# A change to a kernel

A Trainium2 kernel in raw Bass. Each change is traced through the code before it is run; then its result is given, and at the end why.

## The inputs

From the reference program:

~~~python
kernel_name = 'mk_gnn_ffn_d2_gnn_r32_990f7c'
~~~

The reference program's inputs, by name, type and shape:

~~~text
x: float32 [3125, 256]
src: int32 [53125]
dst: int32 [53125]
edge_weight: float32 [53125]
L0_gnn_W1: float32 [256, 1024]
L0_gnn_b1: float32 [1024]
L0_gnn_gamma: float32 [1024]
L0_gnn_beta: float32 [1024]
L0_gnn_W2: float32 [1024, 256]
L0_gnn_b2: float32 [256]
L0_ffn_router_w: float32 [8, 256]
L0_ffn_w1: float32 [8, 256, 256]
L0_ffn_b1: float32 [8, 256]
L0_ffn_w2: float32 [8, 256, 256]
L0_ffn_b2: float32 [8, 256]
L1_gnn_W: float32 [256, 512]
L1_gnn_b: float32 [256]
L1_ffn_gate_w: float32 [256, 16]
L1_ffn_gate_b: float32 [16]
L1_ffn_w1: float32 [16, 256, 512]
L1_ffn_b1: float32 [16, 512]
L1_ffn_w2: float32 [16, 512, 256]
L1_ffn_b2: float32 [16, 256]
L1_ffn_gamma: float32 [256]
L1_ffn_beta: float32 [256]
~~~

## The kernel

This version passes the check below. Parts that the changes do not touch are left out, as marked.

~~~python
import concourse.bass as bass
from concourse import mybir
from contextlib import ExitStack
fp32 = mybir.dt.float32
i32 = mybir.dt.int32
u32 = mybir.dt.uint32
ALU = mybir.AluOpType
ACT = mybir.ActivationFunctionType
AX = mybir.AxisListType
ds = bass.ds
N = 3125
D = 256
NE = 53125
P = 125
T = N // P
DC = D // 128
# ... lines 17 to 19 left out
WIN = KS * 128
GROUP = 6
GROUPS = KS // GROUP
ROUNDS = -(-NE // WIN)
NE_PAD = 25 * WIN
NE_LEN = NE_PAD + ROUNDS * WIN
NO_NODE = 1 << 20
REGION = -(-N // 128) * 128 + 128
U = 5
# ... lines 29 to 31 left out
def gnn_moe(nc, x, src, dst, edge_weight, L0_gnn_W1, L0_gnn_b1, L0_gnn_gamma, L0_gnn_beta, L0_gnn_W2,
            L0_gnn_b2, L0_ffn_router_w, L0_ffn_w1, L0_ffn_b1, L0_ffn_w2, L0_ffn_b2, L1_gnn_W, L1_gnn_b,
# ... lines 34 to 39 left out
    with ctx:
# ... lines 41 to 44 left out
        def sem(name):
            s = nc.alloc_semaphore(f"{name}_{stage[0]}")
            stage_sems.append(s)
            return s
        def end_stage():
            nc.clear_and_free_semaphores(list(stage_sems))
            stage_sems.clear()
            stage[0] += 1
            nc.all_engine_barrier()
# ... lines 54 to 56 left out
        dst_pad = dram("dst_pad", [NE_LEN], i32)
        ew_pad = dram("ew_pad", [NE_LEN])
        xn_dram = dram("xn_dram", [N, D])
        slots_in = dram("slots_in", [max(E0, E1) * REGION, D])
        slots_out = dram("slots_out", [SLOTS, D])
        xres = sb("xres", [P, T, D])
        tok = sb("tok", [P, T, D])
        arena = sb("arena", [128, 32768])
        work = sb("work", [128, 4096])
        def view(t, at, dims, parts=128):
            size = 1
            for d in dims:
                size *= d
            flat = t[0:parts, at:at + size]
            names = "abcd"[:len(dims)]
            if len(dims) == 1:
                return flat
            return flat.rearrange(f"p ({' '.join(names)}) -> p {' '.join(names)}",
                                  **{n: d for n, d in zip(names, dims)})
        h1T = view(arena, 0, [HC, N])
        ROWS = HC * N
        rows = view(arena, ROWS, [KS, D + 1])
        masks = view(arena, ROWS + KS * (D + 1), [KS, P])
        x3 = view(arena, 16384, [T, D], P)
        w1g = view(work, 0, [DC, HID])
        bn6 = view(work, 2048, [HC, T, 6])
        hT = view(work, 3248, [2 * DC, P])
        w2g = view(arena, ROWS, [HC, D])
        b2g_bc = view(arena, ROWS + HC * D, [D])
        gb_bc = view(work, 2304, [D])
        wT = view(arena, 16384 + T * D, [2 * DC, D])
        wraw = view(arena, ROWS, [DC, 2 * D])
        ident = sb("ident", [128, 128])
        ones = sb("ones", [128, 128])
        before = sb("before", [P, P])
# ... lines 92 to 98 left out
        eps = sb("eps", [128, 1])
        pad_i = view(arena, 5120, [179], 25).bitcast(i32)
        pad_z = view(arena, 5376, [179], 25)
# ... lines 102 to 114 left out
        degree = sb("degree", [P, T])
        rdegree = sb("rdegree", [P, T])
        mean_v = sb("mean_v", [P, T])
        mv = sb("mv", [P, T, 2])
        st6 = sb("st6", [P, T, 6])
        rstd = sb("rstd", [P, T])
# ... lines 121 to 124 left out
        vec_rows = view(arena, 4352, [128], VROWS)
        vecs = sb("vecs", [128, VROWS])
        b1g, gam, bet = (vecs[:, i * HC:(i + 1) * HC] for i in range(3))
        EB0, EB1 = 3 * HC, 3 * HC + E0 * F0 // 128
        gateb_bc = sb("gateb_bc", [128, E1])
        router = view(arena, 4608, [D], E0)
        gateT = [sb("gateT0", [128, DC, E0]), sb("gateT1", [128, DC, E1])]
        g_col = sb("g_col", [128, DC])
        i_first = sb("i_first", [1, 1], i32)
# ... lines 134 to 140 stand in the diff
                n[0] += 1
                ins.then_inc(s, 1)
                eng.wait_ge(s, n[0])
            link.count = n
            return link
# ... lines 146 to 170 stand in the diff
                act.dma_start(vec_rows[HC:2 * HC, :], L0_gnn_gamma.rearrange("(m p) -> m p", p=128)).then_inc(s_w, 16)
                act.dma_start(vec_rows[2 * HC:3 * HC, :], L0_gnn_beta.rearrange("(m p) -> m p", p=128)).then_inc(s_w, 16)
                act.dma_start(vec_rows[EB0:EB1, :], L0_ffn_b1.rearrange("e (c p) -> (e c) p", p=128)).then_inc(s_w, 16)
                act.dma_start(vec_rows[EB1:VROWS, :], L1_ffn_b1.rearrange("e (c p) -> (e c) p", p=128)).then_inc(s_w, 16)
                act.dma_start(router[:, :], L0_ffn_router_w).then_inc(s_w, 16)
                act.dma_start(w1g, L0_gnn_W1.rearrange("(c p) h -> p c h", p=128)).then_inc(s_wg, 16)
# ... lines 177 to 185 stand in the diff
                pool.memset(ident[:, :], 0.0).then_inc(s_const, 1)
                pool.memset(ones[:, :], 1.0).then_inc(s_const, 1)
                pool.memset(before[:, :], 1.0).then_inc(s_const, 1)
                pool.memset(eps[:, :], LN_EPS).then_inc(s_const, 1)
                pool.iota(node_row[:, :], [[1, P]], base=0, channel_multiplier=0,
                          allow_small_or_imprecise_dtypes=True).then_inc(s_const, 1)
# ... lines 192 to 199 left out
                pool.memset(degree[:, :], 0.0).then_inc(s_const, 1)
                pool.wait_ge(s_const, 13)
                pool.affine_select(out=ident[:, :], in_=ident[:, :], compare_op=ALU.not_equal, fill=1.0,
# ... lines 203 to 205 left out
            @block.tensor
            def _(pe):
                pe.wait_ge(s_const, 15)
                pe.wait_ge(s_w, 16 * 6)
                nc.tensor.transpose(psum[0][:, 0:VROWS], vec_rows[:, :], ident[0:VROWS, 0:VROWS])
                for c in range(DC):
                    last = nc.tensor.transpose(psum[1][:, c * E0:(c + 1) * E0], router[:, c * 128:(c + 1) * 128], ident[0:E0, 0:E0])
                last.then_inc(s_tr, 1)
                pe.wait_ge(s_cnt, 1)
                nc.tensor.matmul(psum[4][0:1, 0:T + 2], ones[0:P, 0:1], cols, start=True, stop=True).then_inc(s_tr, 1)
            @block.vector
            def _(dve):
# ... lines 218 to 231 stand in the diff
                link(nc.vector.tensor_copy(table[:, :], psum[4][0:1, 0:T + 2]))
                link(nc.vector.memset(table[:, T:T + 1], float(NE)))
                link(nc.vector.tensor_tensor(gaps[:, :], table[:, 1:T + 1], table[:, 0:T], ALU.subtract))
                link(nc.vector.tensor_reduce(scal[:, 0:1], gaps[:, :], AX.X, ALU.max))
                link(nc.vector.tensor_scalar(scal[:, 0:1], scal[:, 0:1], float(WIN), None, ALU.is_gt))
                link(nc.vector.tensor_scalar(scal[:, 1:2], table[:, T + 1:T + 2], 0.0, None, ALU.is_gt))
                link(nc.vector.tensor_tensor(scal[:, 2:3], scal[:, 0:1], scal[:, 1:2], ALU.max))
# ... lines 239 to 274 stand in the diff
            s_row = [sem(f"s_row{layer}_{j}") for j in range(KS)]
            s_local = sem(f"s_local{layer}"); s_mask = sem(f"s_mask{layer}"); s_used = sem(f"s_used{layer}")
            s_sum = sem(f"s_sum{layer}"); s_kept = sem(f"s_kept{layer}"); s_t = sem(f"s_t{layer}")
            s_ht = sem(f"s_ht{layer}"); s_proj = sem(f"s_proj{layer}"); s_post = sem(f"s_post{layer}")
            s_f = sem(f"s_f{layer}"); s_one = sem(f"s_one{layer}")
            s_nop = sem(f"s_nop{layer}"); s_nop2 = sem(f"s_nop2{layer}"); s_tmp = sem(f"s_tmp{layer}")
# ... lines 281 to 288 left out
            with nc.Block() as block:
# ... lines 290 to 295 left out
                @block.sync
                def _(sp):
                    def body(r, g, t, w, rb):
                        sp.wait_ge(s_used, CREDIT + (g - U + 1) * GROUPS)
                        if weighted:
                            sp.sem_inc(s_nop2, 1)
                            sp.wait_ge(s_t, U + g - U + 1)
                        sp.sem_inc(s_nop2, 1)
                        at = sp.value_load(starts[0:1, ds(t, 1)], min_val=0, max_val=NE)
                        at = sp.snap(at + r * WIN)
                        for to, frm in ((meta_src, src_pad), (meta_dst, dst_pad), (meta_ew, ew_pad)):
                            sp.dma_start(to[:, w, :], frm[ds(at, WIN)].rearrange("(p j) -> p j", j=KS)).then_inc(s_meta[w], 16)
                        if weighted:
                            sp.dma_start(fbuf[:, w, :], xn_dram[ds(t * P, P), :]).then_inc(s_meta[w], 16)
                    windows(sp, body)
                @block.gpsimd
                def _(pool):
                    nc.gpsimd.memset(rows[:, :, D:D + 1], 1.0).then_inc(s_one, 1)
                    nc.gpsimd.memset(tok[:, :, :], 0.0).then_inc(s_one, 1) if weighted else None
                    def body(r, g, t, w, rb):
                        pool.wait_ge(s_meta[w], (rb + 1) * META)
                        pool.sem_inc(s_nop, 1)
                        for j in range(KS):
                            if j % GROUP == 0:
                                pool.wait_ge(s_used, CREDIT + (g - 1) * GROUPS + j // GROUP + 1)
                                pool.sem_inc(s_nop, 1)
                            nc.gpsimd.indirect_dma_start(
                                out=rows[:, j, 0:D], out_offset=None, in_=xn_dram[:, :],
                                in_offset=bass.IndirectOffsetOnAxis(ap=meta_src[:, w, j:j + 1], axis=0)).then_inc(s_row[j], 16)
                    windows(pool, body)
                @block.vector
                def _(dve):
# ... lines 328 to 331 left out
                    def body(r, g, t, w, rb):
                        dve.wait_ge(s_meta[w], (rb + 1) * META)
                        nc.vector.tensor_scalar(dst_local[:, w, :], meta_dst[:, w, :], node_base[:, ds(t, 1)], None,
                                                ALU.subtract).then_inc(s_local, 1)
                        dve.wait_ge(s_local, g + 1)
                        for j in range(KS):
                            if j % GROUP == 0:
                                dve.wait_ge(s_used, CREDIT + (g - 1) * GROUPS + j // GROUP + 1)
                            if weighted:
                                m = nc.vector.tensor_scalar(masks[:, j, :], node_row[:, :], dst_local[:, w, j:j + 1],
                                                            meta_ew[:, w, j:j + 1], ALU.is_equal, ALU.mult)
# ... lines 343 to 352 left out
                        nc.vector.tensor_tensor(summed[:, w % 2, 0:D], acc[0:P, 0:D], tok[:, ds(t, 1), :],
                                                ALU.add).then_inc(s_sum, 1)
                        if not weighted:
                            nc.vector.tensor_tensor(degree[:, ds(t, 1)], acc[0:P, D:D + 1], degree[:, ds(t, 1)],
                                                    ALU.add).then_inc(s_sum, 1)
                            for q in range(2):
                                dve.wait_ge(s_proj, 2 * g + q + 1)
                                nc.vector.tensor_tensor(
                                    h1T[:, 4 * q:4 * q + 4, ds(t * P, P)],
                                    psum[4 + q][:, 0:4 * P].rearrange("p (m n) -> p m n", m=4),
                                    b1g[:, 4 * q:4 * q + 4].unsqueeze(2).broadcast_to([128, 4, P]), ALU.add).then_inc(s_post, 1)
                            for m in range(HC):
                                if m % 4 == 0:
                                    dve.wait_ge(s_post, ONE + 2 * g + m // 4 + 1)
                                last = nc.vector.bn_stats(bn6[:, m, ds(t, 1), :], h1T[:, m, ds(t * P, P)])
                        else:
                            dve.wait_ge(s_sum, ONE + g + 1)
                            nc.vector.tensor_scalar(hm[:, w % 2, :], summed[:, w % 2, 0:D], rdegree[:, ds(t, 1)], None,
                                                    ALU.mult).then_inc(s_post, 1)
                            dve.wait_ge(s_proj, g + 1)
                            nc.vector.tensor_tensor(relu_in[:, w % 2, :], psum[4 + w % 2][0:P, 0:D], gb_bc[0:P, :],
                                                    ALU.add).then_inc(s_tmp, 1)
                            dve.wait_ge(s_tmp, ONE + g + 1)
                            nc.vector.scalar_tensor_tensor(x3[:, ds(t, 1), :], relu_in[:, w % 2:w % 2 + 1, :], 0.0,
                                                           xres[:, ds(t, 1), :], ALU.max, ALU.add)
                    windows(dve, body)
                @block.tensor
                def _(pe):
# ... lines 381 to 384 left out
                    def body(r, g, t, w, rb):
# ... lines 386 to 398 left out
                        if not weighted:
                            for c in range(DC):
                                last = nc.tensor.transpose(psum[2][:, c * P:(c + 1) * P], summed[:, w % 2, c * 128:(c + 1) * 128],
                                                           ident[0:P, 0:P])
                            last.then_inc(s_t, 1)
                            pe.wait_ge(s_ht, g + 1)
                            pe.wait_ge(s_post, ONE + 2 * g)
                            for q in range(2):
                                for m in range(4):
                                    for c in range(DC):
                                        last = nc.tensor.matmul(psum[4 + q][:, m * P:(m + 1) * P],
                                                                w1g[:, c, (4 * q + m) * 128:(4 * q + m + 1) * 128],
                                                                hT[:, c, :], start=(c == 0), stop=(c == DC - 1))
                                last.then_inc(s_proj, 1)
                        else:
                            pe.wait_ge(s_post, ONE + g + 1)
                            pe.wait_ge(s_meta[w], (rb + 1) * META)
                            for c in range(2 * DC):
                                frm = fbuf[:, w, c * 128:(c + 1) * 128] if c < DC else hm[:, w % 2, (c - DC) * 128:(c - DC + 1) * 128]
                                last = nc.tensor.transpose(psum[2][:, c * P:(c + 1) * P], frm, ident[0:P, 0:P])
                            last.then_inc(s_t, 1)
                            pe.wait_ge(s_ht, g + 1)
                            pe.wait_ge(s_tmp, ONE + (g - 1 if w >= 1 else g))
                            for c in range(2 * DC):
                                last = nc.tensor.matmul(psum[4 + w % 2][0:P, 0:D], hT[:, c, :], wT[:, c, :],
                                                        start=(c == 0), stop=(c == 2 * DC - 1))
                            last.then_inc(s_proj, 1)
                    windows(pe, body)
                @block.scalar
                def _(act):
                    if weighted:
                        first = act.value_load(i_first[0:1, 0:1], min_val=0, max_val=N - 1)
                        act.dma_start(g_col[:, :], xn_dram[ds(first, 1), :].rearrange("a (c p) -> p (a c)", p=128),
                                      allow_slow_non_contiguous=True).then_inc(s_f, 16)
                        act.wait_ge(s_f, 16)
                    act.sem_inc(s_kept, ONE)
                    def body(r, g, t, w, rb):
                        act.wait_ge(s_sum, ONE + (g + 1) * (1 if weighted else 2))
                        nc.scalar.copy(tok[:, ds(t, 1), :], summed[:, w % 2:w % 2 + 1, 0:D]).then_inc(s_kept, 1)
                        if not weighted:
                            act.wait_ge(s_t, g + 1 + TC)
                            nc.scalar.copy(hT[:, 0:DC, :], psum[2][:, 0:DC * P].rearrange("p (c n) -> p c n", c=DC)).then_inc(s_ht, 1)
                        else:
                            act.wait_ge(s_t, g + 1 + TC)
                            nc.scalar.copy(hT[:, 0:DC, :], psum[2][:, 0:DC * P].rearrange("p (c n) -> p c n", c=DC))
                            for c in range(DC):
                                a = nc.scalar.activation(hT[:, DC + c, :], psum[2][:, (DC + c) * P:(DC + c + 1) * P], ACT.Copy,
                                                         scale=g_col[:, c:c + 1])
                            a.then_inc(s_ht, 1)
                    windows(act, body)
        def dispatch(layer, E, F, w1, w2, softmax_first):
            NT = moe_tiles(E)
            FC = F // 128
            B = T // U
            first = layer == 0
# ... lines 454 to 475 left out
            s_w2 = sem("s_w2"); s_wl = sem("s_wl"); s_bn = sem("s_bn"); s_bns = sem("s_bns"); s_norm = sem("s_norm")
            s_y = sem("s_y"); s_ycopy = sem("s_ycopy"); s_x = sem("s_x"); s_st = sem("s_st"); s_var = sem("s_var")
            s_sq = sem("s_sq"); s_rs = sem("s_rs"); s_tok = sem("s_tok"); s_lt = sem("s_lt"); s_lc = sem("s_lc")
            s_lg = sem("s_lg"); s_lgr = sem("s_lgr"); s_both = sem("s_both"); s_rank = sem("s_rank"); s_rkr = sem("s_rkr")
            s_pos = sem("s_pos"); s_total = sem("s_total"); s_own = sem("s_own"); s_top = sem("s_top"); s_shift = sem("s_shift")
            s_ex = sem("s_ex"); s_sc = sem("s_sc"); s_pad = sem("s_pad"); s_padrow = sem("s_padrow"); s_cum = sem("s_cum")
            with nc.Block() as block:
                @block.sync
                def _(sp):
                    if first:
                        sp.dma_start(w2g, L0_gnn_W2.rearrange("(m p) d -> p m d", p=128)).then_inc(s_w2, 16)
                        sp.dma_start(b2g_bc, L0_gnn_b2.partition_broadcast(128)).then_inc(s_w2, 16)
                        sp.wait_ge(s_w2, 32)
                    for e in range(E):
                        sp.dma_start(w1s[:, e * DC * F:(e + 1) * DC * F].rearrange("p (c f) -> p c f", c=DC),
                                     w1[e].rearrange("(c p) f -> p c f", p=128)).then_inc(s_wl, 16)
                    if not first:
                        sp.wait_ge(s_x, T)
                    for e in range(early):
                        sp.dma_start(w2s[:, e * FC * D:(e + 1) * FC * D].rearrange("p (c d) -> p c d", c=FC),
                                     w2[e].rearrange("(c p) d -> p c d", p=128)).then_inc(s_wl, 16)
                    sp.wait_ge(s_wl, 16 * (E + early))
                    sp.wait_ge(s_padrow, 1)
                    for e in range(E):
                        row = sp.value_load(pad_row[0:1, e:e + 1], min_val=e * REGION, max_val=e * REGION + N)
                        sp.dma_start(slots_in[ds(row, 128), :], zero_rows[:, :]).then_inc(s_pad, 16)
                    sp.wait_ge(s_pad, 16 * E)
                @block.scalar
                def _(act):
# ... lines 505 to 518 left out
                    def roots(b):
                        act.wait_ge(s_var, (b + 1) * U)
                        nc.scalar.activation(mean_v[:, b * U:(b + 1) * U], mv[:, b * U:(b + 1) * U, 1], ACT.Sqrt,
                                             bias=eps[0:P, :]).then_inc(s_sq, 1)
# ... lines 523 to 545 left out
                def _(pool):
                    for t in range(T):
                        if t % U == 0:
                            pool.wait_ge(s_pos, t // U + 1)
                        for k in range(2):
                            nc.gpsimd.indirect_dma_start(
                                out=slots_in[:, :], out_offset=bass.IndirectOffsetOnAxis(ap=pos_in[:, t, k:k + 1], axis=0),
                                in_=tok[:, t, :], in_offset=None).then_inc(s_sc, 16)
                    pool.wait_ge(s_sc, 16 * 2 * T)
                @block.tensor
                def _(pe):
                    def product(t):
                        if t >= 2:
                            pe.wait_ge(s_ycopy, t - 1)
                        for m in range(HC):
                            if t % U == 0:
                                pe.wait_ge(s_norm, t // U * HC + m + 1)
                            last = nc.tensor.matmul(psum[t % 2][0:P, 0:D], h1T[:, m, t * P:(t + 1) * P], w2g[:, m, :],
                                                    start=(m == 0), stop=(m == HC - 1))
                        last.then_inc(s_y, 1)
                    def logits(t):
# ... lines 567 to 570 left out
                        for c in range(DC):
                            last = nc.tensor.matmul(psum[4 + b % 2][0:P, (t % U) * E:(t % U + 1) * E], tT[:, t % 4, c, :],
                                                    gateT[layer][:, c, :], start=(c == 0), stop=(c == DC - 1))
                        last.then_inc(s_lg, 1)
                    def transposes_and_logits(b):
                        for t in range(b * U, (b + 1) * U):
# ... lines 577 to 579 left out
                            for c in range(DC):
                                last = nc.tensor.transpose(psum[2 + t % 2][:, c * P:(c + 1) * P], tok[:, t, c * 128:(c + 1) * 128],
# ... lines 582 to 586 left out
                    def ranks(b):
# ... lines 588 to 592 left out
                        last = nc.tensor.matmul(to, ones[0:P, 0:P], cum[:, b * U:(b + 1) * U, :].rearrange("p t e -> p (t e)"), start=False, stop=True)
# ... lines 594 to 618 left out
                def _(dve):
# ... lines 620 to 764 left out
        def experts_stage(layer, E, F, w1, w2, act_fn):
            NT = moe_tiles(E)
            FC = F // 128
            eb = EB0 if layer == 0 else EB1
            w1s, w2s, early = expert_weights(layer, E, F)
            _, _, _, _, tile_expert, tile_row, _ = routing(E)
            G = 8
            S = 4
            assert NT % G == 0 and G % S == 0
            xin = view(work, 0, [S, D])
# ... lines 775 to 777 left out
            s_xi = [sem(f"s_xi{layer}_{w}") for w in range(S)]
            s_yo = [sem(f"s_yo{layer}_{q}") for q in range(2)]
            s_xt = sem(f"s_xt{layer}"); s_xc = sem(f"s_xc{layer}"); s_h = sem(f"s_h{layer}"); s_hc = sem(f"s_hc{layer}")
            s_g = sem(f"s_g{layer}"); s_gc = sem(f"s_gc{layer}"); s_o2 = sem(f"s_o2{layer}"); s_oc = sem(f"s_oc{layer}")
            s_gb = sem("s_gb"); s_w2l = sem(f"s_w2l{layer}"); s_went = sem(f"s_went{layer}"); s_stored = sem(f"s_stored{layer}")
            with nc.Block() as block:
                def groups(eng, body, engine=None):
                    def step(i, more):
                        experts = []
                        if engine is not None:
                            _, experts = nc.values_load_multi_w_load_instructions(
# ... lines 789 to 794 left out
                def _(sp):
                    def load(n, slot):
                        row = sp.value_load(tile_row[0:1, ds(n, 1)], min_val=0, max_val=E * REGION - 128)
                        sp.dma_start(xin[:, slot, :], slots_in[ds(row, 128), :]).then_inc(s_xi[slot], 16)
                    for w in range(S):
                        load(w, w)
                    if layer == 1:
                        sp.dma_start(fbet_bc, L1_ffn_beta.partition_broadcast(128)).then_inc(s_gb, 16)
                        sp.dma_start(fgam_bc[:, :], L1_ffn_gamma.partition_broadcast(128)).then_inc(s_gb, 16)
# ... lines 804 to 816 left out
                @block.tensor
                def _(pe):
                    def x_transposes(i, w):
                        pe.wait_ge(s_xi[w % S], (i * (G // S) + w // S + 1) * 16)
                        for c in range(DC):
                            at = (w % 2) * D + c * 128
                            last = nc.tensor.transpose(psum[4 + w % S // 2][:, at:at + 128], xin[:, w % S, c * 128:(c + 1) * 128], ident[:, :])
                        last.then_inc(s_xt, 1)
# ... lines 825 to 829 left out
                    def body(i, experts, more):
                        def first_product(w):
                            pe.wait_ge(s_xc, i * (G // 2) + w // 2 + 1)
                            pe.wait_ge(s_gc, i * G + w + 1)
                            for c in range(DC):
                                last = nc.tensor.matmul(psum[w % S][:, 0:F], xT[:, w % S, c * 128:(c + 1) * 128],
                                                        w1s[:, ds(experts[w] * (DC * F) + c * F, F)], start=(c == 0), stop=(c == DC - 1))
                            last.then_inc(s_h, 1)
                        def hidden_transposes(w):
                            pe.wait_ge(s_hc, i * G + w + 1)
                            for c in range(FC):
                                last = nc.tensor.transpose(psum[w % S][:, c * 128:(c + 1) * 128], hN[:, w % 2, c * 128:(c + 1) * 128], ident[:, :])
                            last.then_inc(s_g, 1)
                        def second_product(w):
                            pe.wait_ge(s_gc, S + i * G + w + 1)
                            pe.wait_ge(s_oc, i * (G // 2) + w // 2 + 1)
                            for c in range(FC):
                                last = nc.tensor.matmul(psum[6 + w % S // 2][:, (w % 2) * D:(w % 2) * D + D],
                                                        hTt[:, w % 2, c * 128:(c + 1) * 128],
                                                        w2s[:, ds(experts[w] * (FC * D) + c * D, D)], start=(c == 0), stop=(c == FC - 1))
                            last.then_inc(s_o2, 1)
# ... lines 851 to 865 left out
                @block.scalar
                def _(act):
                    act.sem_inc(s_gc, S)
                    def body(i, experts, more):
                        for w in range(G):
                            act.wait_ge(s_g, 2 + i * G + w + 1)
                            act.wait_ge(s_o2, i * G + w + 1)
                            for c in range(FC):
                                last = nc.scalar.activation(hTt[:, w % 2, c * 128:(c + 1) * 128], psum[w % S][:, c * 128:(c + 1) * 128], act_fn,
                                                            bias=vecs[:, ds(experts[w] * FC + (eb + c), 1)])
                            last.then_inc(s_gc, 1)
                    groups(act, body, mybir.EngineType.Activation)
                @block.vector
                def _(dve):
                    dve.sem_inc(s_oc, 2)
                    if layer == 1:
                        dve.wait_ge(s_gb, 32)
                        nc.vector.tensor_tensor(xres[:, :, :], xres[:, :, :], fbet_bc[0:P, :].unsqueeze(1).broadcast_to([P, T, D]), ALU.add)
# ... lines 884 to 909 left out
                @block.gpsimd
                def _(pool):
                    pool.sem_inc(s_stored, 2)
                    def body(i, experts, more):
                        for q in range(G // 2):
                            pool.wait_ge(s_oc, 2 + i * (G // 2) + q + 1)
                            pool.sem_inc(s_went, 1)
                            pool.dma_start(slots_out[ds((i * (G // 2) + q) * 256, 256), :].rearrange("(w p) d -> p w d", w=2),
                                           y_out[:, q % 2, :, :]).then_inc(s_yo[q % 2], 16)
                            if q:
                                pool.wait_ge(s_yo[(q - 1) % 2], (i * (G // 4) + (q - 1) // 2 + 1) * 16)
                                pool.sem_inc(s_stored, 1)
                        pool.wait_ge(s_yo[1], (i + 1) * (G // 4) * 16)
                        pool.sem_inc(s_stored, 1)
                    groups(pool, body)
        def combine(layer, E, NT, b2):
            NQ = 10
            B = T // U
            first = layer == 0
            ygath = view(arena, 0, [NQ, D], P)
            part = view(arena, NQ * D, [2, D], P)
            b2e = view(work, 0, [D], E)
            combT = view(work, D, [4, P], 16)
            wts, pos, _, comb, _, _, _ = routing(E)
            s_b2 = sem("s_b2"); s_yg = [sem(f"s_yg{n}") for n in range(NQ)]
# ... lines 935 to 945 stand in the diff
                        sp.wait_ge(s_n, (b + 1) * U)
                        sp.dma_start(to[:, b * U:(b + 1) * U, :], tok[:, b * U:(b + 1) * U, :]).then_inc(s_io, 16)
                    sp.wait_ge(s_io, 16 * B)
                @block.gpsimd
                def _(pool):
                    for t in range(T):
                        for k in range(2):
                            n = 2 * t + k
                            if n >= NQ:
                                pool.wait_ge(s_c, (t - NQ // 2) * 2 + k + 1)
                            nc.gpsimd.indirect_dma_start(
                                out=ygath[:, n % NQ, :], out_offset=None, in_=slots_out[0:NT * 128, :],
# ... lines 958 to 963 stand in the diff
                            pe.wait_ge(s_cc, t - 1)
                        nc.tensor.transpose(psum[t % 2][0:E, 0:P], comb[:, t, :], ident[0:P, 0:P]).then_inc(s_ct, 1)
                        if t >= 4:
                            pe.wait_ge(s_c, (t - 4) * 2 + 1)
                        to = psum[2 + t % 4][0:P, 0:D]
                        nc.tensor.matmul(to, ident[0:P, 0:P], tok[:, t, :], start=True, stop=False)
                        if first:
                            nc.tensor.matmul(to, ident[0:P, 0:P], xres[:, t, :], start=False, stop=False)
                        pe.wait_ge(s_cc, t + 1)
                        nc.tensor.matmul(to, combT[0:E, t % 4, :], b2e, start=False, stop=True).then_inc(s_bb, 1)
                @block.scalar
                def _(act):
                    def copies(b):
                        for t in range(b * U, (b + 1) * U):
                            act.wait_ge(s_ct, t + 1)
                            if t >= 4:
                                act.wait_ge(s_bb, t - 3)
                            nc.scalar.copy(combT[0:E, t % 4, :], psum[t % 2][0:E, 0:P]).then_inc(s_cc, 1)
                    copies(0)
                    for b in range(B):
                        if b + 1 < B:
                            copies(b + 1)
                        act.wait_ge(s_var, (b + 1) * U)
                        nc.scalar.activation(mean_v[:, b * U:(b + 1) * U], mv[:, b * U:(b + 1) * U, 1], ACT.Sqrt,
                                             bias=eps[0:P, :]).then_inc(s_sq, 1)
                @block.vector
                def _(dve):
                    def add_rows(t):
                        for k in range(2):
# ... lines 993 to 998 left out
                            nc.vector.scalar_tensor_tensor(result[:, t, :] if k else part[:, t % 2, :], ygath[:, n % NQ, :],
                                                           wts[:, t, k:k + 1], part[:, t % 2, :] if k else psum[2 + t % 4][0:P, 0:D],
                                                           ALU.mult, ALU.add).then_inc(s_c, 1)
                        dve.wait_ge(s_c, 2 * t + 2)
                        nc.vector.bn_stats(st6[:, t, :], result[:, t, :]).then_inc(s_st, 1)
                        dve.wait_ge(s_st, t + 1)
                        nc.vector.bn_aggr(mv[:, t, :], st6[:, t, :]).then_inc(s_var, 1)
                    def normalise(b):
                        dve.wait_ge(s_sq, b + 1)
                        nc.vector.reciprocal(rstd[:, b * U:(b + 1) * U], mean_v[:, b * U:(b + 1) * U]).then_inc(s_rs, 1)
                        dve.wait_ge(s_rs, b + 1)
                        for n, t in enumerate(range(b * U, (b + 1) * U)):
                            if first:
                                nc.vector.tensor_scalar(tok[:, t, :], xres[:, t, :], mv[:, t, 0:1], rstd[:, t:t + 1],
                                                        ALU.subtract, ALU.mult).then_inc(s_n, 1)
                            else:
                                nc.vector.scalar_tensor_tensor(tok[:, t, :], tok[:, t, :], mv[:, t, 0:1], fgam_bc[0:P, :],
                                                               ALU.subtract, ALU.mult).then_inc(s_gain, 1)
                        if not first:
                            for t in range(b * U, (b + 1) * U):
# ... lines 1019 to 1024 stand in the diff
                        if b:
                            normalise(b - 1)
# ... lines 1027 to 1056 stand in the diff
        pad_row_all = sb("pad_row", [1, 16], i32)
        def routing(E):
            return (wts_all, pos_all, pos_in_all, comb_all[:, 0:T * E].rearrange("p (t e) -> p t e", e=E),
                    tile_expert_all, tile_row_all, pad_row_all)
        def expert_weights(layer, E, F):
            if layer == 0:
# ... lines 1063 to 1070 stand in the diff
        end_stage()
# ... lines 1072 to 1079 stand in the diff
        dispatch(1, E1, F1, L1_ffn_w1, L1_ffn_w2, False)
        end_stage()
        experts_stage(1, E1, F1, L1_ffn_w1, L1_ffn_w2, ACT.Relu)
        end_stage()
        combine(1, E1, moe_tiles(E1), L1_ffn_b2)
        end_stage()
_INS = ['x', 'src', 'dst', 'edge_weight', 'L0_gnn_W1', 'L0_gnn_b1', 'L0_gnn_gamma', 'L0_gnn_beta', 'L0_gnn_W2', 'L0_gnn_b2',
        'L0_ffn_router_w', 'L0_ffn_w1', 'L0_ffn_b1', 'L0_ffn_w2', 'L0_ffn_b2', 'L1_gnn_W', 'L1_gnn_b', 'L1_ffn_gate_w',
# ... lines 1088 to 1103 left out
~~~

## The check

Each version is built for the chip and then run in the instruction-level simulator with its race detector on. The run must end, and the outputs must be finite and agree with the reference within bounds. A version can fail by a data race, a semaphore race, a deadlock, NaN or inf, wrong values, a read of memory that it has not written, or a refusal by the build. The simulator fills memory that was never written with NaN and refuses most reads of bytes that still belong to an earlier tile.

## Change 1, to the kernel above

~~~diff
--- before.py
+++ after.py
@@ -134,7 +134,8 @@
         psum = [ctx.enter_context(nc.psum_tensor(f"bank{i}", [128, 512], fp32)) for i in range(8)]
         s_x = sem("s_x"); s_w = sem("s_w"); s_const = sem("s_const"); s_pad = sem("s_pad")
         s_dst = sem("s_dst"); s_tr = sem("s_tr"); s_dve = sem("s_dve"); s_cnt = sem("s_cnt")
-        s_wg = sem("s_wg")
+        s_wg = sem("s_wg"); s_next = sem("s_next"); s_dstb = sem("s_dstb")
+        s_st = sem("s_st"); s_var = sem("s_var"); s_sq = sem("s_sq"); s_n = sem("s_n"); s_xn = sem("s_xn")
         def chain(eng, s):
             n = [0]
             def link(ins):
@@ -146,25 +147,30 @@
         dst_a = view(arena, 2048, [NE // P], P).bitcast(i32)
         dst_b = view(arena, 2560, [NE // P], P).bitcast(i32)
         dst_f = view(arena, 3072, [NE // P], P)
-        lt = view(arena, 3584, [NE // P], P)
+        lt = view(arena, 6144, [2, NE // P], P)
         cols = view(arena, 4096, [T + 2], P)
         with nc.Block() as block:
             @block.sync
             def _(sp):
+                sp.dma_start(dst_a, dst.rearrange("(p c) -> p c", p=P)).then_inc(s_dst, 16)
+                sp.wait_ge(s_next, 1)
+                sp.dma_start(dst_b[0:P - 1, :], dst[1:1 + (P - 1) * (NE // P)].rearrange("(p c) -> p c", p=P - 1)).then_inc(s_dstb, 16)
+                sp.dma_start(dst_b[P - 1:P, 0:NE // P - 1], dst[1 + (P - 1) * (NE // P):NE].rearrange("(p c) -> p c", p=1)).then_inc(s_dstb, 16)
+                sp.dma_start(xres[:, :, :], x.rearrange("(t p) d -> p t d", p=P)).then_inc(s_x, 16)
                 sp.dma_start(dst_pad[0:NE].rearrange("(p c) -> p c", p=P), dst.rearrange("(p c) -> p c", p=P)).then_inc(s_pad, 16)
-                sp.dma_start(xres[:, :, :], x.rearrange("(t p) d -> p t d", p=P)).then_inc(s_x, 16)
                 sp.dma_start(src_pad[0:NE].rearrange("(p c) -> p c", p=P), src.rearrange("(p c) -> p c", p=P)).then_inc(s_pad, 16)
                 sp.dma_start(ew_pad[0:NE].rearrange("(p c) -> p c", p=P), edge_weight.rearrange("(p c) -> p c", p=P)).then_inc(s_pad, 16)
-                sp.dma_start(dst_a, dst.rearrange("(p c) -> p c", p=P)).then_inc(s_dst, 16)
                 sp.wait_ge(s_const, 3)
                 tail = lambda a: a[NE:NE_PAD].rearrange("(p c) -> p c", p=25)
                 sp.dma_start(tail(dst_pad), pad_i[:, :]).then_inc(s_pad, 16)
                 sp.dma_start(tail(src_pad), pad_z[:, :].bitcast(i32)).then_inc(s_pad, 16)
                 sp.dma_start(tail(ew_pad), pad_z[:, :]).then_inc(s_pad, 16)
+                xn_rows = xn_dram.rearrange("(t p) d -> p t d", p=P)
+                for b in range(T // U):
+                    sp.wait_ge(s_n, (b + 1) * U)
+                    sp.dma_start(xn_rows[:, b * U:(b + 1) * U, :], tok[:, b * U:(b + 1) * U, :]).then_inc(s_xn, 16)
                 sp.wait_ge(s_pad, 16 * 6)
-                sp.dma_start(dst_b, dst_pad[1:NE + 1].rearrange("(p c) -> p c", p=P)).then_inc(s_dst, 16)
-                sp.wait_ge(s_x, 16)
-                sp.wait_ge(s_dst, 32)
+                sp.wait_ge(s_xn, 16 * (T // U))
             @block.scalar
             def _(act):
                 act.dma_start(vec_rows[0:HC, :], L0_gnn_b1.rearrange("(m p) -> m p", p=128)).then_inc(s_w, 16)
@@ -177,9 +183,12 @@
                 act.dma_start(gateT[1][:, :, :], L1_ffn_gate_w.rearrange("(c p) e -> p c e", p=128)).then_inc(s_wg, 16)
                 act.dma_start(gateb_bc[:, :], L1_ffn_gate_b.partition_broadcast(128)).then_inc(s_wg, 16)
                 act.dma_start(i_first[:, :], src[0:1].rearrange("(a n) -> a n", a=1)).then_inc(s_wg, 16)
+                act.wait_ge(s_var, T)
+                nc.scalar.activation(mean_v[:, :], mv[:, :, 1], ACT.Sqrt, bias=eps[0:P, :]).then_inc(s_sq, 1)
                 act.wait_ge(s_wg, 16 * 4)
             @block.gpsimd
             def _(pool):
+                pool.memset(dst_b, NO_NODE).then_inc(s_next, 1)
                 pool.memset(pad_i[:, :], NO_NODE).then_inc(s_const, 1)
                 pool.memset(pad_z[:, :], 0.0).then_inc(s_const, 1)
                 pool.memset(zero_rows[:, :], 0.0).then_inc(s_const, 1)
@@ -218,14 +227,22 @@
                 link = chain(dve, s_dve)
                 dve.wait_ge(s_const, 15)
                 link(nc.vector.memset(cols, 0.0))
-                dve.wait_ge(s_dst, 32)
+                dve.wait_ge(s_dst, 16)
                 link(nc.vector.tensor_copy(dst_f, dst_a))
                 for t in range(1, T):
-                    link(nc.vector.tensor_scalar(lt, dst_f, float(t * P), None, ALU.is_lt))
-                    link(nc.vector.tensor_reduce(cols[:, t:t + 1], lt, AX.X, ALU.add))
-                link(nc.vector.tensor_copy(lt, dst_b))
-                link(nc.vector.tensor_tensor(lt, lt, dst_f, ALU.is_lt))
-                nc.vector.tensor_reduce(cols[:, T + 1:T + 2], lt, AX.X, ALU.add).then_inc(s_cnt, 1)
+                    nc.vector.tensor_scalar(lt[:, t % 2, :], dst_f, float(t * P), 0.0, ALU.is_lt, ALU.add,
+                                            accum_out=cols[:, t:t + 1]).then_inc(s_dve, 1)
+                    link.count[0] += 1
+                dve.wait_ge(s_dstb, 32)
+                link(nc.vector.tensor_copy(lt[:, 0, :], dst_b))
+                link(nc.vector.tensor_tensor(lt[:, 1, :], lt[:, 0, :], dst_f, ALU.is_lt))
+                nc.vector.tensor_reduce(cols[:, T + 1:T + 2], lt[:, 1, :], AX.X, ALU.add).then_inc(s_cnt, 1)
+                dve.wait_ge(s_x, 16)
+                for t in range(T):
+                    nc.vector.bn_stats(st6[:, t, :], xres[:, t, :]).then_inc(s_st, 1)
+                for t in range(T):
+                    dve.wait_ge(s_st, t + 1)
+                    nc.vector.bn_aggr(mv[:, t, :], st6[:, t, :]).then_inc(s_var, 1)
                 dve.wait_ge(s_tr, 2)
                 nc.vector.tensor_copy(vecs[:, :], psum[0][:, 0:VROWS])
                 nc.vector.tensor_copy(gateT[0][:, :, :], psum[1][:, 0:DC * E0].rearrange("p (c e) -> p c e", c=DC))
@@ -239,36 +256,11 @@
                 link(nc.vector.tensor_scalar(rounds[:, :], scal[:, 2:3], float(ROUNDS - 1), 1.0, ALU.mult, ALU.add))
                 link(nc.vector.tensor_scalar(scal[:, 3:4], scal[:, 2:3], -1.0, 1.0, ALU.mult, ALU.add))
                 link(nc.vector.tensor_scalar(starts[:, :], table[:, :], scal[:, 3:4], None, ALU.mult))
-        def layer_norm(tag, xin, xout, store, first=False, keep=None, affine=None):
-            s_st = sem(f"s_st{tag}"); s_var = sem(f"s_var{tag}"); s_n = sem(f"s_n{tag}"); s_io = sem(f"s_io{tag}")
-            with nc.Block() as block:
-                @block.vector
-                def _(dve):
-                    for t in range(T):
-                        nc.vector.bn_stats(st6[:, t, :], xin[:, t, :]).then_inc(s_st, 1)
-                    for t in range(T):
-                        dve.wait_ge(s_st, t + 1)
-                        nc.vector.bn_aggr(mv[:, t, :], st6[:, t, :]).then_inc(s_st, 1)
-                    dve.wait_ge(s_var, 1)
-                    nc.vector.reciprocal(rstd[:, :], mean_v[:, :]).then_inc(s_st, 1)
-                    dve.wait_ge(s_st, 2 * T + 1)
-                    for t in range(T):
-                        nc.vector.tensor_scalar(xout[:, t, :], xin[:, t, :], mv[:, t, 0:1], rstd[:, t:t + 1],
-                                                ALU.subtract, ALU.mult).then_inc(s_n, 1)
-                @block.scalar
-                def _(act):
-                    if keep is not None:
-                        nc.scalar.copy(keep[:, :, :], xin[:, :, :])
-                    act.wait_ge(s_st, 2 * T)
-                    nc.scalar.activation(mean_v[:, :], mv[:, :, 1], ACT.Sqrt, bias=eps[0:P, :]).then_inc(s_var, 1)
-                @block.sync
-                def _(sp):
-                    if store is not None:
-                        dst_v = store.rearrange("(t p) d -> p t d", p=P)
-                        for b in range(T // U):
-                            sp.wait_ge(s_n, (b + 1) * U)
-                            sp.dma_start(dst_v[:, b * U:(b + 1) * U, :], xout[:, b * U:(b + 1) * U, :]).then_inc(s_io, 16)
-                        sp.wait_ge(s_io, 16 * (T // U))
+                dve.wait_ge(s_sq, 1)
+                link(nc.vector.reciprocal(rstd[:, :], mean_v[:, :]))
+                for t in range(T):
+                    nc.vector.tensor_scalar(tok[:, t, :], xres[:, t, :], mv[:, t, 0:1], rstd[:, t:t + 1],
+                                            ALU.subtract, ALU.mult).then_inc(s_n, 1)
         def graph(layer):
             weighted = layer == 1
             s_meta = [sem(f"s_meta{layer}_{w}") for w in range(U)]
@@ -935,11 +927,16 @@
             s_ct = sem("s_ct"); s_cc = sem("s_cc"); s_bb = sem("s_bb"); s_c = sem("s_c")
             s_st = sem("s_st"); s_var = sem("s_var"); s_sq = sem("s_sq"); s_rs = sem("s_rs")
             s_n = sem("s_n"); s_gain = sem("s_gain"); s_io = sem("s_io")
+            s_v = sem("s_v"); s_vt = sem("s_vt"); s_vd = sem("s_vd")
             result = xres if first else tok
             with nc.Block() as block:
                 @block.sync
                 def _(sp):
                     sp.dma_start(b2e, b2).then_inc(s_b2, 16)
+                    if first:
+                        sp.dma_start(wraw, L1_gnn_W.rearrange("(o p) i -> p o i", p=128)).then_inc(s_v, 16)
+                        sp.dma_start(gb_bc, L1_gnn_b.partition_broadcast(128)).then_inc(s_v, 16)
+                        sp.wait_ge(s_v, 32)
                     sp.wait_ge(s_b2, 16)
                     to = (xn_dram if first else out).rearrange("(t p) d -> p t d", p=P)
                     for b in range(B):
@@ -958,6 +955,13 @@
                                 in_offset=bass.IndirectOffsetOnAxis(ap=pos[:, t, k:k + 1], axis=0)).then_inc(s_yg[n % NQ], 16)
                 @block.tensor
                 def _(pe):
+                    if first:
+                        pe.wait_ge(s_v, 32)
+                        for i in range(2 * DC):
+                            for o in range(DC):
+                                at = (i % 2) * D + o * 128
+                                last = nc.tensor.transpose(psum[6 + i // 2][:, at:at + 128], wraw[:, o, i * 128:(i + 1) * 128], ident[:, :])
+                        last.then_inc(s_vt, 1)
                     pe.wait_ge(s_b2, 16)
                     for t in range(T):
                         if t >= 2:
@@ -1019,6 +1023,13 @@
                                 dve.wait_ge(s_gain, t + 1)
                                 nc.vector.scalar_tensor_tensor(tok[:, t, :], tok[:, t, :], rstd[:, t:t + 1], xres[:, t, :],
                                                                ALU.mult, ALU.add).then_inc(s_n, 1)
+                    if first:
+                        nc.vector.tensor_scalar(rdegree[:, :], degree[:, :], 1.0, None, ALU.max).then_inc(s_vd, 1)
+                        dve.wait_ge(s_vd, 1)
+                        nc.vector.reciprocal(rdegree[:, :], rdegree[:, :])
+                        dve.wait_ge(s_vt, 1)
+                        for i in range(DC):
+                            nc.vector.tensor_copy(wT[:, 2 * i:2 * i + 2, :], psum[6 + i][:, :].rearrange("p (i o) -> p i o", i=2))
                     for b in range(B):
                         for t in range(b * U, b * U + 3):
                             add_rows(t)
@@ -1027,30 +1038,6 @@
                         for t in range(b * U + 3, (b + 1) * U):
                             add_rows(t)
                     normalise(B - 1)
-        def second_layer_start():
-            s_v = sem("s_v"); s_vt = sem("s_vt"); s_vd = sem("s_vd")
-            with nc.Block() as block:
-                @block.sync
-                def _(sp):
-                    sp.dma_start(wraw, L1_gnn_W.rearrange("(o p) i -> p o i", p=128)).then_inc(s_v, 16)
-                    sp.dma_start(gb_bc, L1_gnn_b.partition_broadcast(128)).then_inc(s_v, 16)
-                    sp.wait_ge(s_v, 32)
-                @block.tensor
-                def _(pe):
-                    pe.wait_ge(s_v, 32)
-                    for i in range(2 * DC):
-                        for o in range(DC):
-                            at = (i % 2) * D + o * 128
-                            last = nc.tensor.transpose(psum[2 + i // 2][:, at:at + 128], wraw[:, o, i * 128:(i + 1) * 128], ident[:, :])
-                    last.then_inc(s_vt, 1)
-                @block.vector
-                def _(dve):
-                    nc.vector.tensor_scalar(rdegree[:, :], degree[:, :], 1.0, None, ALU.max).then_inc(s_vd, 1)
-                    dve.wait_ge(s_vd, 1)
-                    nc.vector.reciprocal(rdegree[:, :], rdegree[:, :]).then_inc(s_vd, 1)
-                    dve.wait_ge(s_vt, 1)
-                    for b in range(DC):
-                        nc.vector.tensor_copy(wT[:, 2 * b:2 * b + 2, :], psum[2 + b][:, :].rearrange("p (i o) -> p i o", i=2))
         wts_all = sb("wts", [P, T, 2]); pos_all = sb("pos", [P, T, 2], i32); pos_in_all = sb("pos_in", [P, T, 2], i32)
         comb_all = sb("comb_all", [P, T * 16])
         tile_expert_all = sb("tile_expert", [1, 64], i32); tile_row_all = sb("tile_row", [1, 64], i32)
@@ -1063,8 +1050,6 @@
                 return view(arena, 27304, [E * DC * F]), view(arena, 0, [E * (F // 128) * D]), 0
             return view(arena, 0, [E * DC * F]), view(arena, E * DC * F, [E * (F // 128) * D]), 10
         end_stage()
-        layer_norm("a", xres, tok, xn_dram)
-        end_stage()
         graph(0)
         end_stage()
         dispatch(0, E0, F0, L0_ffn_w1, L0_ffn_w2, True)
@@ -1072,8 +1057,6 @@
         experts_stage(0, E0, F0, L0_ffn_w1, L0_ffn_w2, ACT.Gelu)
         end_stage()
         combine(0, E0, moe_tiles(E0), L0_ffn_b2)
-        end_stage()
-        second_layer_start()
         end_stage()
         graph(1)
         end_stage()
~~~

### Trace

1. The diff, in order.
- New semaphores s_next, s_dstb, s_st, s_var, s_sq, s_n, s_xn in the first stage.
- `lt` becomes `[2, NE // P]` at arena 6144.
- Sync queue: dst_a is loaded first, dst_b comes from `dst` itself in two DMAs, x follows, and five stores of tok to xn_dram are added; the waits on s_x and `s_dst, 32` go.
- Scalar: a Sqrt from mv to mean_v. Gpsimd: a memset of dst_b.
- Vector: counting by `accum_out`, then bn_stats, bn_aggr, reciprocal and normalisation into tok.
- `layer_norm` and its stage go.
- `second_layer_start` moves into `combine` when `first`, using banks 6 and 7 in place of 2 and 3. Two `end_stage()` calls go.

2. Sizes. NE // P = 53125 / 125 = 425. The tail is 25 × 179 = 4475, so NE_PAD = 57600, WIN = 2304, KS = 18. T = 25, U = 5, DC = 2. HC·N is 25000 if HC = 8, which agrees with two q halves of four m.

3. Does the new `lt` overlap live data? It covers 6144 to 6994. The printed neighbours are dst_a 2048–2473, dst_b 2560–2985, dst_f 3072–3497, cols 4096–4123, vec_rows 4352–4480, router 4608–4864, pad_i 5120–5299 and pad_z 5376–5555. None meets it. Some declarations (zero_rows among them) are left out, but zero_rows is still read in dispatch, after graph(0) has filled h1T from arena 0 to 25000, so it cannot lie at 6144.

4. Is every byte of dst_b written, with the right values? `dst[1:1 + (P - 1) * (NE // P)]` has 124·425 = 52700 elements and fills rows 0 to 123. The last row takes `dst[52701:53125]`, 424 elements, into columns 0 to 423. Column 424 of row 124 keeps `pool.memset(dst_b, NO_NODE)`. The old load read dst_pad[53125] there, which is also NO_NODE. The contents are therefore the same.
The memset increments s_next and sync does `sp.wait_ge(s_next, 1)` before both DMAs, so the overwrite is ordered. Each DMA adds 16 to s_dstb, and 32 is the full sum of both, which the Trainium skill (the DMA page) requires before the data counts as landed. An intermediate count is never used.

5. s_dst now receives one DMA and is waited at 16. s_pad still has three body stores and three tail stores, 96, waited at `16 * 6`. The memset of dst_b does not touch s_const, so the waits at 3, 13 and 15 keep their meaning.

6. Counting loop. For t = 1, slot 1 of `lt` and cols[:,1] are written; for t = 2, slot 0; for t = 12, slot 0; for t = 24, slot 0 and cols[:,24]. The test `is_lt` gives 0 or 1, and the accumulator sums 425 fp32 values, exact. This reading takes the reduction to be op1, add; the printed lines do not state it otherwise. The operands are fp32 SBUF, with a [P,1] fp32 output.
dst_f and the memset of cols were both linked, so reads and overwrites there are ordered.

7. Does the count stay right? Each instruction adds 1 to s_dve and `link.count[0] += 1` mirrors it; `link.count = n` is the same list. The next `link(nc.vector.tensor_copy(lt[:, 0, :], dst_b))` waits for a value that includes all 24. So the loop's 24 cols columns are complete before the comparison, and hence before s_cnt and the matmul that reads cols.

8. Is there an unordered overwrite of `lt`? Nothing reads `lt` in the loop, so no read hazard exists. t and t + 2 write the same slot, and the copy of dst_b directly follows t = 24 on slot 0, with only a wait on s_dstb. All are vector writes over the same addresses in the same ascending order. The Trainium skill (the VectorE page) calls the queue strictly in order with a pipeline flush, but warns that the flush does not cover read after write and that an instruction not held can start earlier. It does not say that a write after write can be reversed. The loop's contents of `lt` are scrap; only the copy's value matters, and it is the last write issued and itself waited on before it is read. This stays a residual risk if the detector asks for a semaphore between writes of one engine.

9. Comparison: lt[:,0] is read after its link wait, lt[:,1] is written and linked, then reduced. t = 23's write of slot 1 is covered by the count in step 7. Closed.

10. Norm statistics. `dve.wait_ge(s_x, 16)` covers xres. bn_stats increments s_st 25 times and bn_aggr waits t + 1, so st6 is ready. Scalar waits `s_var, T` = 25, then reads mv and eps. It never waits on s_const for eps. The vector queue waited `s_const, 15` before everything, so any s_var increment follows the eps memset; scalar inherits that order.

11. Vector waits `s_tr, 2`, which needs s_cnt, s_w and s_const; none depends on later vector work. Then `s_sq, 1` needs s_var only. The scalar wait on s_var comes after all its DMA issues, so s_w and s_wg loads are already issued. Sync waits s_n after all loads are issued. No cycle.

12. The reciprocal is linked before rstd is read. mv was complete before s_sq. tok[:, t] writes raise s_n to 5, 10, ..., 25, and store b waits (b + 1)·5. s_xn reaches 80 and sync waits `16 * (T // U)` = 80, so xn_dram is whole before graph(0). xres is intact, and tok holds what the removed stage left.

13. `combine(0)` memory. ygath is arena 0–2560, part 2560–3072, wT 22784–23808, wraw 25000–26024. b2e is work 0–256, combT 256–756, gb_bc 2304–2560. All are disjoint. Expert weights in the arena are dead after the preceding `end_stage()`. In graph(1), rows overlay wraw after it has been consumed, while x3 ends at 22784, exactly where wT starts.

14. `combine` PSUM. comb transposes use banks 0 and 1, `to` uses 2 to 5. The new transposes use 6 + i // 2 with i = 0..3: banks 6, 6, 7, 7, at columns 0/128 and 256/384. The vector copies wait `s_vt, 1`, set by the last transpose, and matmuls complete in order. No bank is shared with the row work.

15. s_v gets 32 from two DMAs, and tensor and sync wait for 32. degree is final from graph(0). `max` is followed by a wait on s_vd before the in-place reciprocal. rdegree, wT and gb_bc are next read in graph(1), after block end and barrier. The dropped s_vd increment had no waiter. The new names do not repeat the others printed in combine. No caller of the removed functions is printed.

16. Weighing. The riskiest access is the unwaited reuse of `lt` slots, of which only the final copy matters; its link wait covers the loop. After that comes the accumulator form's meaning. Banks, arena ranges and counts close with numbers. The forecast is a pass, with a data race report on `lt` as the main alternative.

Verdict before the run: it passes the check (chance of passing: 74 in 100).

### Result

The version failed with a data race.

~~~text
RaceCondition: Single-core race (core 0)
WRITE(arena) without proper synchronization with prior op WRITE(arena) which is DVE instruction #3, but this WRITE is only synchronized with DVE instructions through #2.
Prior Instruction I-129 : DVE TensorScalarPtr wait:S[s_dve_0]>=2 out=[dt.float32@arena_set+6569:[[32768, 125], [1, 425]], dt.float32@arena_set+4097:[[32768, 125], [1, 1]]] in=[dt.float32@arena_set+3072:[[32768, 125], [1, 425]], 125, 0] op0=AluOpType.is_lt reverse0=False op1=AluOpType.add reverse1=False apply_transpose=False is_tensor_scalar_addr=False is_scalar_tensor_tensor=False is_tensor_tensor_scan=False negate_second_output=False  update:S[s_dve_0]++1
Current Instruction I-131 : DVE TensorScalarPtr out=[dt.float32@arena_set+6569:[[32768, 125], [1, 425]], dt.float32@arena_set+4099:[[32768, 125], [1, 1]]] in=[dt.float32@arena_set+3072:[[32768, 125], [1, 425]], 375, 0] op0=AluOpType.is_lt reverse0=False op1=AluOpType.add reverse1=False apply_transpose=False is_tensor_scalar_addr=False is_scalar_tensor_tensor=False is_tensor_tensor_scan=False negate_second_output=False  update:S[s_dve_0]++1
~~~

## Trying a fix

Step 8 left this open: I-129 (t = 1) and I-131 (t = 3) both write slot 1 of `lt` at +6569, ordered only through #2. Each slot reuse needs a wait for the write two passes back, and the `dst_b` copy needs one for t = 24.

~~~diff
--- before.py
+++ after.py
@@ -231,7 +231,9 @@
                 link(nc.vector.tensor_copy(dst_f, dst_a))
                 for t in range(1, T):
+                    dve.wait_ge(s_dve, link.count[0] - 1)
                     nc.vector.tensor_scalar(lt[:, t % 2, :], dst_f, float(t * P), 0.0, ALU.is_lt, ALU.add,
                                             accum_out=cols[:, t:t + 1]).then_inc(s_dve, 1)
                     link.count[0] += 1
+                dve.wait_ge(s_dve, link.count[0])
                 dve.wait_ge(s_dstb, 32)
                 link(nc.vector.tensor_copy(lt[:, 0, :], dst_b))
~~~

Before t = 3 the count is 4, so the wait is for 3, which covers t = 1; before the copy it is 26, which covers t = 24. No count changes and no wait exceeds the increments already issued. The increment of t - 1 may still be pending, as with the `s_st` waits after the bn_stats loop. The remaining risk is a fault that this race hid, in the merged normalisation or in `combine`. Chance of passing: 87 in 100.

The patched version passed the check.

The run confirms that both waits together clear the reported pair and that no further fault shows; it does not test the wait before the `dst_b` copy alone, and the patched version was not run on a chip. The patch cures the fault for the check. It gives up only overlap between vector instructions two passes apart and between t = 24 and the copy; the two slots, `accum_out` and the merged stages stay.

## Why change 1 failed

The rule that decides the case comes from the message: queue order alone does not order two overlapping writes of one vector engine; a wait issued between them must cover the first, by its own increment or by one ordered after it, or an explicit drain must stand between them. Before the change, `link(...)` supplied it, since each instruction that wrote `lt` was followed by a wait for its own increment. The loop kept the increment and the count and dropped the wait.

In the named pair neither value of `lt` is read, and the accumulator columns differ.

On a chip. Only the checker objects to this; by the code and the pages no harm to the result on a chip follows (not run).

The trace in hindsight. Step 8 went wrong. It found the exact pair ("t and t + 2 write the same slot") and that no wait lies between them, then let it go because "The loop's contents of `lt` are scrap". It left open whether the detector asks for a semaphore between two writes of one engine, and a pass was still forecast; the run shows that such an unordered pair counts as a data race, whether or not the value is read.

Step 16's "its link wait covers the loop" does not answer the risk it is set against. That wait is issued after the copy, so it orders none of the loop's writes before the copy; the patched version has a wait in front of it. Step 7's count is right for `cols`, but serves only what follows that wait. Step 8 also credits the strictly in-order queue to the VectorE page; the TensorE and PSUM pages state it. Its "in the same ascending order" is not supported for the `dst_b` copy, since the VectorE page describes a two-port mode, open to a copy within SBUF, that writes both halves of the output at once.

To carry over. When a chained wait after each vector instruction is reduced to an increment and a bumped count, list every buffer rewritten by a later instruction, scratch outputs included, and find a wait issued between the two writes that covers the first, or an explicit drain between them. A wait after the second write does not order the pair.
